# A change to a kernel

A Trainium2 kernel in raw Bass. Each change is traced through the code before it is run; then its result is given, and at the end why.

## The inputs

From the reference program:

~~~python
kernel_name = 'mk_perceiver_d1_seqx_r2_88ca54'
~~~

The reference program's inputs, by name, type and shape:

~~~text
x: float32 [8, 64, 512]
ctx_1024: float32 [8, 512, 512]
L0_xattn_w_cq: float32 [512]
L0_xattn_b_cq: float32 []
L0_xattn_w_c: float32 [512]
L0_xattn_b_c: float32 []
L0_xattn_w_q: float32 [512]
L0_xattn_b_q: float32 []
L0_xattn_W_l: float32 [512, 2048]
L0_xattn_b_l: float32 [512]
L0_attn_Wqkv_w: float32 [1536, 512]
L0_attn_Wqkv_b: float32 [1536]
L0_attn_conv_w: float32 [512, 512, 3]
L0_attn_conv_b: float32 [512]
L0_attn_out_w: float32 [512, 512]
L0_attn_out_b: float32 [512]
L0_ffn_gate_w: float32 [14, 512]
L0_ffn_w1: float32 [14, 512, 1024]
L0_ffn_b1: float32 [14, 1024]
L0_ffn_w2: float32 [14, 1024, 512]
L0_ffn_b2: float32 [14, 512]
~~~

## The kernel

This version passes the check below. Parts that the changes do not touch are left out, as marked.

~~~python
from contextlib import ExitStack
import concourse.bass as bass
from concourse import mybir
F32 = mybir.dt.float32
F32R = mybir.dt.float32r
I32 = mybir.dt.int32
U32 = mybir.dt.uint32
BF16 = mybir.dt.bfloat16
ALU = mybir.AluOpType
ACT = mybir.ActivationFunctionType
AX = mybir.AxisListType
P = 128
B, S = 8, 64
D = 512
Q = 512
KT = D // P
N = B * S
NT = N // P
# ... lines 19 to 26 left out
EPS = 1e-5
# ... lines 28 to 35 left out
def perceiver_kernel(nc, t, out):
    ctx = ExitStack()
    with ctx:
# ... lines 39 to 50 left out
        before = sb("before", [P, P])
        expert_row_i = sb("expert_row_i", [P, E], I32); over_row_i = sb("over_row_i", [P, OVER], I32)
        causal = sb("causal", [P, S])
        eps = sb("eps", [P, 1])
# ... lines 55 to 59 left out
        wcq = sb("wcq", [P, KT]); wq = sb("wq", [P, KT]); wc = sb("wc", [P, KT])
        scal = sb("scal", [P, 3]); bsum = sb("bsum", [P, 1])
# ... lines 62 to 65 left out
        x_res = sb("x_res", [P, NT, D])
# ... lines 67 to 123 left out
        slot_row_i = c2q[:, 0:P].bitcast(I32)
        over_e, over_r = (c2q[:, at:at + E * MORE] for at in (2 * P, 2 * P + P // 2))
        over_e_i, over_r_i = over_e.bitcast(I32), over_r.bitcast(I32)
        st = sb("st", [P, NT, 6]); mv = sb("mv", [P, NT, 2])
        sd = sb("sd", [P, NT]); rstd = sb("rstd", [P, NT])
# ... lines 129 to 144 left out
        slot_k = sb("slot_k", [P, 2, NT]); slot_i = sb("slot_i", [P, 2, NT], I32)
# ... lines 146 to 168 left out
        blk_f = sb("blk_f", [P, 2, MAX_BLOCKS]); blk_i = sb("blk_i", [P, 2, MAX_BLOCKS], I32)
        steps = sb("steps", [P, 4])
        np_f = sb("np_f", [P, 4]); np_s = sb("np_s", [P, 2]); pairs_i = sb("pairs_i", [P, 2], I32)
        b1_sb = sb("b1_sb", [P, 2, FT])
        banks = ctx.enter_context(nc.psum_tensor("banks", [P, 8, 512], F32))
# ... lines 174 to 182 left out
        x_in = [sem(f"x_in{n}") for n in range(NT)]
        qkv_high, qk_low, c_low = map(sem, ("qkv_high", "qk_low", "c_low"))
        wl_high, wl_low = sem("wl_high"), sem("wl_low")
        part_high = [sem(f"part_high{q}") for q in range(4)]; part_low = [sem(f"part_low{q}") for q in range(4)]
        conv_high, conv_low, pool_low, o_low = map(sem, ("conv_high", "conv_low", "pool_low", "o_low"))
        part_taken = sem("part_taken")
        q2c_taken, widths_in, score_params_in = sem("q2c_taken"), sem("widths_in"), sem("score_params_in")
# ... lines 190 to 197 left out
        normed, var_ready, root_ready = sem("normed"), sem("var_ready"), sem("root_ready")
        cT_psum, cT_ready, cw_ready = sem("cT_psum"), sem("cT_ready"), sem("cw_ready")
# ... lines 200 to 230 left out
        y_gathered = [[sem(f"y_gathered{n}_{c}") for c in range(2)] for n in range(NT)]
# ... lines 232 to 235 left out
        def tile(n):
            return slice(n * P, (n + 1) * P)
        def turn_bank(l, n):
            return TB if l == 2 else Z[n] if l == 1 or n >= 2 else (TR, CQ)[n]
# ... lines 240 to 247 left out
        def conv_half(i):
            return CONV_ORDER[i // 2], slice(2 * (i % 2), 2 * (i % 2) + 2), slice(
                KT * CONV_ORDER[i // 2] + 2 * (i % 2), KT * CONV_ORDER[i // 2] + 2 * (i % 2) + 2)
        def pieces(part, n):
            return parts_ahead[:, n - 1] if part == 0 and n else parts[:, part]
        def source(part, n):
            return (cT[:, :, tile(n)], c2qT, ccT, cqT)[part]
        def sixth(i):
            return slice(D * i // 2, D * (i + 1) // 2)
        def sixth_hi(i):
            return qkv_hi[i // 2][:, :, D * (i % 2) // 2:D * (i % 2 + 1) // 2]
        def wl_half(i):
            at = KT * WL_ORDER[i // 2] + KT * (i % 2) // 2
            return slice(at, at + KT // 2)
# ... lines 262 to 270 left out
        def _(sp):
            def load_x(n):
                sp.dma_start(x_res[:, n, :], t["x"][tile(n), :]).then_inc(x_in[n], 16)
# ... lines 274 to 322 left out
            def load_half(b, half, arrived):
                u, at = b % 2, slice(2 * half * F, 2 * (half + 1) * F)
# ... lines 325 to 360 left out
                    load_w2(2 * i + u - 2, u)
                    e = expert_of(sp, 2 * i + u)
                    sp.wait_ge(h_psum, 2 * i + u - 1)
                    sp.dma_start(w1[:, u, :].rearrange("p (k f) -> p k f", k=KT),
                                 t["w1"][bass.ds(e, 1)].rearrange("o (k p) f -> p (o k) f", p=P)) \
                        .then_inc(w1_in[u], 16)
            last = sp.value_load(pairs_i[0:1, 1:2], min_val=E // 2 - 1, max_val=MAX_BLOCKS // 2 - 1)
            for u in range(2):
                sp.wait_ge(y_psum, 2 * last + u + 1)
                load_w2(2 * last + u, u)
            for n in range(NT):
                if n < NT // 2:
                    sp.wait_ge(final_ready, n + 1)
                else:
                    sp.wait_ge(final_last, n + 1 - NT // 2)
                sp.dma_start(out[tile(n), :], got[:, n, 0, :]).then_inc(out_stored, 16)
            sp.wait_ge(out_stored, 16 * NT)
        @block.scalar
        def _(act):
# ... lines 380 to 390 stand in the diff
                    "p (k n) -> p k n", k=KT), ACT.Copy).then_inc(cT_ready, 1)
            def widen_first():
                act.wait_ge(widths_in, 32)
                act.wait_ge(cT_ready, 1)
                for k in range(KT):
                    nc.scalar.activation(cwT[:, k, tile(0)], cT[:, k, tile(0)], ACT.Identity, bias=wq[:, k:k + 1],
                                         scale=wcq[:, k:k + 1]).then_inc(cw_ready, 1)
# ... lines 398 to 403 stand in the diff
                elif part == 1:
                    act.wait_ge(c2qT_ready, n + 1)
                elif part == 2:
                    act.wait_ge(cc_ready, n + 1)
                    if n:
                        act.wait_ge(z_psum, n)
                else:
                    act.wait_ge(cqT_ready, n + 1)
                nc.scalar.activation(pieces(part, n)[:, 0], source(part, n), ACT.Copy).then_inc(part_high[part], 1)
            def exp_scores(n):
                act.wait_ge(nmax_ready, n + 1)
                if n:
                    act.wait_ge(aT_psum, n)
                nc.scalar.activation(att[:, :], SC[:, :], ACT.Exp, bias=nmax[:, n:n + 1],
                                     accum_out=asum[:, n:n + 1]).then_inc(exp_done, 1)
            def turn_weights(n):
                act.wait_ge(aT_psum, n + 1)
                if n:
                    act.wait_ge(cq_psum, n)
                nc.scalar.activation(attT[:, :, :], TR[:, :].rearrange("p (k n) -> p k n", k=KT),
                                     ACT.Copy).then_inc(aT_ready, 1)
            def exp_maxima(n):
                act.wait_ge(msub_ready, n + 1)
                nc.scalar.activation(mT[:, :, :], mT[:, :, :], ACT.Exp).then_inc(mexp_done, 1)
            def copy_c2qT(n):
                act.wait_ge(c2qT_psum, n + 1)
                nc.scalar.activation(c2qT, TR[:, :].rearrange("p (k n) -> p k n", k=KT),
                                     ACT.Copy).then_inc(c2qT_ready, 1)
            def high_qkv(i):
                if i == 0:
                    act.wait_ge(wqkv_in, 16)
                    act.wait_ge(first_psum, NT)
# ... lines 436 to 446 stand in the diff
            for n in range(2, NT):
                copy_cT(0, n)
                high_part(0, n)
            turn_weights(0)
            exp_maxima(0)
            for i in range(2, 6):
                high_wl(i)
            copy_c2qT(0)
            high_part(1, 0)
            high_part(3, 0)
            high_wl(6)
            high_wl(7)
            exp_scores(1)
            for n in range(1, NT):
                turn_weights(n)
                high_part(2, n - 1)
                exp_maxima(n)
                if n == 2:
                    for i in range(4):
                        high_qkv(i)
                copy_c2qT(n)
                high_part(1, n)
                high_part(3, n)
# ... lines 470 to 473 left out
                if n == NT - 2:
                    act.wait_ge(zero_made, 2)
                    act.dma_start(rows_dram.rearrange("(b p) d -> p b d", p=P),
                                  zero_rows.unsqueeze(1).to_broadcast([P, ROW_BLOCKS, D])).then_inc(rows_zeroed, 16)
            high_part(2, NT - 1)
            def take(g):
# ... lines 480 to 482 left out
                if what == "v":
                    nc.scalar.activation(vN[:, n, :], bank[:, :], ACT.Copy).then_inc(fill_taken, 1)
# ... lines 485 to 487 left out
                if what == "conv":
                    f = FILLS[g][2]
                    nc.scalar.activation(qT[:, f, 2 * P * n:2 * P * (n + 1)],
                                         bank[:, 0:2 * P], ACT.Identity,
                                         bias=conv_b[:, f:f + 1]).then_inc(fill_taken, 1)
                    return
                for i in range(2):
                    f = FILLS[g][2] + i
                    dst, bias = (qT if f < KT else kT)[:, f % KT, 2 * P * n:2 * P * (n + 1)], qkv_b[:, f:f + 1]
                    ins = nc.scalar.activation(dst, bank[:, 2 * P * i:2 * P * (i + 1)], ACT.Identity, bias=bias)
                ins.then_inc(fill_taken, 1)
            def exponentials(m):
# ... lines 500 to 502 left out
                nc.scalar.activation(prb[:, m % 2], sco[:, m % 2], ACT.Exp, scale=SCALE) \
                    .then_inc(pexp_done, 1)
            def copy_prT(m):
# ... lines 506 to 508 left out
                for i in range(2):
                    nc.scalar.activation(prT[:, m % 2, 4 * i:4 * i + 4, :],
                                         PT[i][:, :].rearrange("p (c n) -> p c n", n=P),
                                         ACT.Copy).then_inc(pT_ready, 1)
            def high_conv(i):
# ... lines 514 to 516 left out
                nc.scalar.activation(conv_hi[tap][:, ks, :], conv[:, tiles, :], ACT.Copy).then_inc(conv_high, 1)
            def split_ahead(b, parts):
                for k in parts:
                    act.wait_ge(ahead_in[2 * b + k // 2], 16)
                    nc.scalar.activation(ahead_hi[b][k], ahead_raw[b][k], ACT.Copy).then_inc(hi_ready, 1)
            def split_hi(u, arrived, loaded, parts):
                act.wait_ge(arrived, loaded)
                for k in parts:
                    nc.scalar.activation(w1_hi[:, u, k * F:(k + 1) * F], w1[:, u, k * F:(k + 1) * F],
                                         ACT.Copy).then_inc(hi_ready, 1)
            def exp_logits(n):
                act.wait_ge(top_ready, n + 1)
                nc.scalar.activation(lg[:, n, :], lgc[:, n, :], ACT.Exp, bias=lneg[:, n:n + 1],
                                     accum_out=lsum[:, n:n + 1]).then_inc(lexp_done, 1)
                nc.scalar.activation(top2[:, n, :], top[:, n, 0:2], ACT.Exp, bias=lneg[:, n:n + 1]) \
# ... lines 532 to 546 left out
            take(piece("qk", 1, 4))
            exponentials(1)
            take(piece("qk", 1, 6))
            copy_prT(0)
            high_conv(4)
            take(piece("v", 1))
            high_conv(5)
            take(piece("v", 2))
            copy_prT(1)
            exponentials(2)
            take(piece("v", 3))
            exponentials(3)
            copy_prT(2)
            take(piece("conv", 0, 0))
            take(piece("conv", 0, 1))
            split_ahead(0, range(2))
            copy_prT(3)
            split_ahead(0, range(2, 3))
            take(piece("conv", 0, 2))
# ... lines 566 to 572 stand in the diff
            exponentials(4)
            take(piece("conv", 1, 1))
            take(piece("conv", 1, 2))
            exponentials(5)
            copy_prT(4)
            take(piece("conv", 1, 3))
            split_ahead(1, range(1))
            exponentials(6)
            copy_prT(5)
            copy_prT(6)
            copy_cT(2, 0)
            exponentials(7)
            root(1)
            copy_prT(7)
            copy_cT(2, 1)
            split_ahead(1, range(1, 2))
            root(2)
            copy_cT(2, 2)
            root(3)
# ... lines 592 to 596 left out
            def gelu(b, u, loaded, first=False):
                act.wait_ge(hT_psum, b + 1)
                for f in range(FT):
                    if f == 0:
                        act.wait_ge(b1_in[u], loaded)
                    ins = nc.scalar.activation(hT[:, u, f, :], HT[f // 4][:, tile(f % 4)], ACT.Gelu,
                                               bias=b1_sb[:, u, f:f + 1])
# ... lines 604 to 606 left out
                if not first:
                    act.wait_ge(gelu_half, b + 1)
                    nc.scalar.activation(h_hi[u], hT[:, u, 0:G, :], ACT.Copy).then_inc(h_high, 1)
            def high_w2(b, u, loaded):
                act.wait_ge(w2_in[u], loaded)
                for i in range(CH):
                    at = slice(2 * i * D, 2 * (i + 1) * D)
                    nc.scalar.activation(w2_hi[u][i], w2[:, u, at], ACT.Copy).then_inc(w2_high, 1)
# ... lines 615 to 617 left out
            def store_y(b, u, turn=None):
                row = rows_of(act, b)
                if turn is not None:
                    act.wait_ge(y_psum, b + 3)
                    act.wait_ge(y_free[u], 16 * turn)
                    nc.scalar.activation(ysb[:, u, :], YP[:, :], ACT.Copy).then_inc(y_taken, 1)
# ... lines 624 to 642 left out
                    split_hi(u, w1_in[u], 16 * i, range(KT))
                    if u == 0:
                        high_w2(2 * i - 1, 1, 16 * i)
                    else:
                        high_w2(2 * i, 0, 16 * i + 16)
                    store_y(2 * i - 2 + u, u, i)
                    if u == 0:
                        gelu(2 * i - 1, 1, 16 * i)
                    else:
                        gelu(2 * i, 0, 16 * i + 16)
            last = act.value_load(pairs_i[0:1, 1:2], min_val=E // 2 - 1, max_val=MAX_BLOCKS // 2 - 1)
            gelu(2 * last + 1, 1, 16 * last + 16, True)
            act.wait_ge(y_free[1], 16 * last + 16)
            for c in range(2):
                act.wait_ge(half_psum, c + 1)
                nc.scalar.activation(ysb[:, 1, c * D // 2:(c + 1) * D // 2], HALF[c], ACT.Copy).then_inc(half_taken, 1)
                if c == 0:
                    act.wait_ge(lastT_psum, 2)
                    nc.scalar.activation(last_wT[:, 1], XT[:, :].rearrange("p (t n) -> p t n", t=NT),
# ... lines 662 to 667 stand in the diff
            pool.wait_ge(pool_step, 3)
            nc.gpsimd.affine_select(out=ident[:, :], in_=ident[:, :], pattern=[[-1, P]], compare_op=ALU.not_equal,
                                    fill=1.0, base=0, channel_multiplier=1).then_inc(consts, 1)
            pool.wait_ge(consts, 1)
            nc.gpsimd.affine_select(out=before[:, :], in_=before[:, :], pattern=[[1, P]], compare_op=ALU.is_gt,
                                    fill=0.0, base=0, channel_multiplier=-1).then_inc(consts, 1)
            for j in range(2):
                pool.wait_ge(consts, 2 + j)
                v = causal[S * j:S * (j + 1), :]
                nc.gpsimd.affine_select(out=v, in_=v, pattern=[[-1, S]], compare_op=ALU.is_ge, fill=MASKED,
                                        base=0, channel_multiplier=1).then_inc(consts, 1)
            pool.wait_ge(consts, 4)
            nc.gpsimd.memset(ones[:, :], 1.0).then_inc(consts, 1)
            nc.gpsimd.memset(ones_bf[:, :], 1.0).then_inc(consts, 1)
            nc.gpsimd.memset(batt[:, :, :], 0.0).then_inc(consts, 1)
# ... lines 683 to 688 stand in the diff
            for dst, src in ((qkv_b, "qkv_bT"), (conv_b, "conv_bT")):
                pool.dma_start(dst[:, :], t[src]).then_inc(params_in, 16)
            pool.dma_start(bl_row[:, :], t["b_l"].to_broadcast([P, D])).then_inc(params_in, 16)
            pool.dma_start(ob_row[:, :], t["out_b"].to_broadcast([P, D])).then_inc(params_in, 16)
            pool.dma_start(gate[:, :, :], t["gateT"].rearrange("(k p) e -> p k e", p=P)).then_inc(params_in, 16)
            pool.wait_ge(zero_made, 2)
            for i in range(3):
                pool.dma_start(b2_sb[32 * i:32 * i + E, :], t["b2"]).then_inc(params_in, 16)
            for u in range(2):
                pool.dma_start(b1_sb[:, u, :], t["b1T"][u]).then_inc(b1_in[u], 16)
            def norm_probabilities(m):
                pool.wait_ge(hrec_ready, m + 1)
                nc.gpsimd.tensor_tensor(prb[:, m % 2], prb[:, m % 2],
                                        hrec[:, m % 2, :].unsqueeze(2).to_broadcast([P, H, S]),
                                        ALU.mult).then_inc(pr_ready, 1)
            for i in range(4, 6):
                pool.wait_ge(qkv_high, i + 1)
                nc.gpsimd.tensor_tensor(wqkv_lo[:, :, sixth(i)], wqkv[:, :, sixth(i)],
                                        sixth_hi(i).bitcast(F32), ALU.subtract).then_inc(pool_low, 1)
# ... lines 708 to 740 left out
            pool.sem_inc(gather_turn, 1)
            for n in range(NT):
                for c in range(2):
                    pool.indirect_dma_start(got[:, n, c, :], None, rows_dram,
                                            bass.IndirectOffsetOnAxis(ap=slot_i[:, c, n:n + 1], axis=0)) \
                        .then_inc(y_gathered[n][c], 16)
            for n in range(NT // 2):
                pool.wait_ge(clipped, n + 1)
                nc.gpsimd.tensor_tensor(got[:, n, 0, :], got[:, n, 0, :], x_res[:, n, :], ALU.add) \
                    .then_inc(final_ready, 1)
        @block.vector
        def _(dve):
            step = [0]
            def link(ins):
                step[0] += 1
                ins.then_inc(dve_step, 1)
                dve.wait_ge(dve_step, step[0])
            def variance(n):
# ... lines 759 to 765 stand in the diff
            def norm(n):
                link(nc.vector.bn_stats(st[:, n, :], x_res[:, n, :]))
                var, r, h = mv[:, n, 1:2], rstd[:, n:n + 1], sd[:, n:n + 1]
                link(nc.vector.bn_aggr(mv[:, n, :], st[:, n, :]))
                link(nc.vector.tensor_scalar(var, var, EPS, None, ALU.add))
                link(nc.vector.tensor_scalar(r.bitcast(I32), var.bitcast(I32), -0.5, 1597463007.0, ALU.mult, ALU.add))
                scale = 1.0
                for _ in range(3):
                    link(nc.vector.tensor_scalar(h, r, r, var, ALU.mult, ALU.mult))
                    link(nc.vector.scalar_tensor_tensor(r, h, 3.0 * scale * scale, r, ALU.subtract, ALU.mult))
                    scale = -2.0 * scale ** 3
# ... lines 777 to 803 stand in the diff
                    nc.vector.tensor_scalar(cwT[:, k, tile(n)], cT[:, k, tile(n)], wcq[:, k:k + 1], wq[:, k:k + 1],
                                            ALU.mult, ALU.add).then_inc(cw_ready, 1)
            def score_maxima(n):
                dve.wait_ge(s_psum, n + 1)
                nc.vector.tensor_reduce(nmax[:, n:n + 1], SC[:, :], AX.X, ALU.max, negate=True) \
                    .then_inc(nmax_ready, 1)
            def token_sums(n):
                dve.wait_ge(r_psum, n + 1)
                dve.wait_ge(nmax_ready, n + 1)
                link(nc.vector.scalar_tensor_tensor(msum[:, n:n + 1], nmax[:, n:n + 1], -1.0, MI[:, 0:1],
                                                    ALU.mult, ALU.add))
                nc.vector.tensor_scalar(msum[:, n:n + 1], msum[:, n:n + 1], bsum[:, 0:1], None, ALU.add) \
                    .then_inc(m_ready, 1)
            def token_maxima(n):
                dve.wait_ge(mT_psum, n + 1)
                link(nc.vector.tensor_copy(mT[:, :, :], MI[0:1, P:2 * P].rearrange("p (j s) -> p j s", j=2)))
                link(nc.vector.tensor_reduce(mmax[:, :], mT[:, :, :], AX.X, ALU.max))
                nc.vector.tensor_tensor(mT[:, :, :], mT[:, :, :], mmax[:, :].unsqueeze(2).to_broadcast([1, 2, S]),
                                        ALU.subtract).then_inc(msub_ready, 1)
            def token_shares(n):
                dve.wait_ge(exp_done, n + 1)
                link(nc.vector.reciprocal(arec[:, n:n + 1], asum[:, n:n + 1]))
                dve.wait_ge(mexp_done, n + 1)
                link(nc.vector.tensor_reduce(msb[:, :], mT[:, :, :], AX.X, ALU.add))
                link(nc.vector.reciprocal(msb[:, :], msb[:, :]))
                nc.vector.tensor_tensor(mT[:, :, :], mT[:, :, :], msb[:, :].unsqueeze(2).to_broadcast([1, 2, S]),
# ... lines 830 to 841 left out
            def low_part(part, n):
                dve.wait_ge(part_high[part], n + 1)
                nc.vector.tensor_tensor(pieces(part, n)[:, 1], source(part, n), pieces(part, n)[:, 0].bitcast(F32),
                                        ALU.subtract).then_inc(part_low[part], 1)
            def low_wl(i):
                dve.wait_ge(wl_high, i + 1)
                nc.vector.tensor_tensor(wl_lo[:, wl_half(i), :], wl[:, wl_half(i), :],
                                        wl_hi[:, wl_half(i), :].bitcast(F32), ALU.subtract).then_inc(wl_low, 1)
            def low_qkv(i):
                dve.wait_ge(qkv_high, i + 1)
                nc.vector.tensor_tensor(wqkv_lo[:, :, sixth(i)], wqkv[:, :, sixth(i)],
                                        sixth_hi(i).bitcast(F32), ALU.subtract).then_inc(qk_low, 1)
            def times_batch_sum(n):
# ... lines 855 to 859 left out
                nc.vector.tensor_tensor(cqT.rearrange("p k (b s) -> p k b s", b=2),
                                        cT[:, :, tile(n)].rearrange("p k (b s) -> p k b s", b=2),
                                        q2cT[:, :, 2 * n:2 * n + 2].unsqueeze(3).to_broadcast([P, KT, 2, S]),
                                        ALU.mult).then_inc(cqT_ready, 1)
            def times_c2q(n):
                dve.wait_ge(c2qT_ready, n + 1)
                nc.vector.tensor_tensor(ccT, c2qT, cT[:, :, tile(n)], ALU.mult).then_inc(cc_ready, 1)
            def add_z(n):
                dve.wait_ge(z_psum, n + 1)
                link(nc.vector.tensor_tensor(x_res[:, n, :], Z[n][:, :], x_res[:, n, :], ALU.add))
                norm(n)
            def low_c(n):
                dve.wait_ge(cT_ready, NT + n + 1)
                nc.vector.tensor_tensor(c_lo[:, :, tile(n)], turn_bank(1, n)[:, :].rearrange("p (k n) -> p k n", k=KT),
                                        c_hi[:, :, tile(n)].bitcast(F32), ALU.subtract).then_inc(c_low, 1)
            def add_bias(n):
                dve.wait_ge(normed, n + 1)
                link(nc.vector.tensor_tensor(x_res[:, n, :], x_res[:, n, :], bl_row[:, :], ALU.add))
            def split_b2():
                low, spare = b2_sb[32:32 + E, :], c_hi[32:32 + E, 0, :]
                link(nc.vector.tensor_copy(spare, low))
# ... lines 881 to 890 stand in the diff
            low_part(0, 1)
            dve.wait_ge(score_params_in, 16 * SCORE_PARAMS)
            link(nc.vector.tensor_reduce(bsum[:, :], scal[:, :], AX.X, ALU.add))
            token_sums(0)
            low_part(0, 2)
            widen(1)
            token_maxima(0)
            low_part(0, 3)
            token_shares(0)
            norm_sums(0)
            put_shares(0)
            low_wl(2)
            low_wl(3)
            low_wl(4)
            low_wl(5)
            times_batch_sum(0)
            low_part(1, 0)
            times_c2q(0)
            low_part(3, 0)
            score_maxima(1)
            token_sums(1)
            low_wl(6)
            low_wl(7)
            for n in range(1, NT):
                token_maxima(n)
                low_part(2, n - 1)
# ... lines 917 to 928 left out
                low_part(1, n)
                times_c2q(n)
                low_part(3, n)
# ... lines 932 to 935 left out
                    dve.wait_ge(params_in, 16 * PARAMS)
                    for i in range(NT):
                        add_bias(i)
                    split_b2()
                if n == 2:
                    low_qkv(2)
                    low_qkv(3)
                if n >= 2:
                    low_c(n - 2)
            low_part(2, NT - 1)
            add_z(NT - 2)
            dve.wait_ge(consts, CONSTS)
            link(nc.vector.tensor_copy(ident_bf[:, :], ident[:, :]))
            link(nc.vector.tensor_copy(before_bf[:, :], before[:, :]))
            link(nc.vector.tensor_copy(causal_bf[:, :, :], causal[:, :].unsqueeze(1).to_broadcast([P, 8, S])))
            link(nc.vector.tensor_copy(expert_row[:, :], expert_row_i[:, :]))
            link(nc.vector.tensor_copy(over_row[:, :], over_row_i[:, :]))
            link(nc.vector.tensor_scalar(offset[:, :], expert_row[:, :], float(P), None, ALU.mult))
            link(nc.vector.tensor_scalar(beyond[:, :], expert_row[:, :], float(P * (MORE - 1)), float(P * (E - 1)),
# ... lines 955 to 961 stand in the diff
            def softmax(m):
                u = m % 2
                dve.wait_ge(sc_psum, m + 1)
                if m >= 2:
                    dve.wait_ge(pexp_done, m - 1)
                scores = PS.rearrange("p b (g k) -> p (b g) k", k=S)
                link(nc.vector.tensor_reduce(hmax[:, :], scores, AX.X, ALU.max))
                nc.vector.tensor_tensor(sco[:, u], scores, hmax[:, :].unsqueeze(2).to_broadcast([P, H, S]),
                                        ALU.subtract).then_inc(sub_ready, 1)
            def sums(m):
                dve.wait_ge(pexp_done, m + 1)
                if m >= 2:
                    dve.wait_ge(pr_ready, m - 1)
                link(nc.vector.tensor_reduce(hsum[:, m % 2, :], prb[:, m % 2], AX.X, ALU.add))
                nc.vector.reciprocal(hrec[:, m % 2, :], hsum[:, m % 2, :]).then_inc(hrec_ready, 1)
            def take_out(m):
                n = m % NT
                dve.wait_ge(o_psum, 2 * m + 2)
                for w in range(2):
                    src = out_bank(w)[:, 2 * P * w:2 * P * (w + 1)].rearrange("p (h b s) -> p h b s", h=2, b=2)
                    bias = qkv_b[:, 2 * KT + w:3 * KT:2].unsqueeze(2).unsqueeze(3).to_broadcast([P, 2, 2, S])
                    if m < NT:
                        dst = o_hi[:, w:KT:2, 2 * n:2 * n + 2, 1:S + 1]
                    else:
                        dst = cT[:, w:KT:2, tile(n)].rearrange("p h (b s) -> p h b s", b=2)
                    nc.vector.tensor_tensor(dst, src, bias, ALU.add).then_inc(o_ready, 1)
                if m >= NT:
                    return
                for w in range(2):
                    dve.wait_ge(o_ready, 2 * m + w + 1)
                    for hp in range(2):
                        k, b = w + 2 * hp, 2 * (n % 2)
                        at = 2 * P * w + P * hp
                        nc.vector.scalar_tensor_tensor(
# ... lines 996 to 998 left out
                            o_hi[:, k, 2 * n:2 * n + 2, 1:S + 1].bitcast(F32), ALU.add, ALU.subtract).then_inc(o_low, 1)
            def low_conv(i):
                dve.wait_ge(conv_high, i + 1)
                tap, ks, tiles = conv_half(i)
                nc.vector.tensor_tensor(conv_lo[:, tiles, :], conv[:, tiles, :], conv_hi[tap][:, ks, :].bitcast(F32),
                                        ALU.subtract).then_inc(conv_low, 1)
            def add_out_bias(n):
                dve.wait_ge(normed, 2 * NT)
                link(nc.vector.tensor_tensor(x_res[:, n, :], x_res[:, n, :], ob_row[:, :], ALU.add))
            def finish(n):
                dve.wait_ge(out_psum, n + 1)
                nc.vector.tensor_tensor(x_res[:, n, :], pb[(len(FILLS) + n) % 2][:, :], x_res[:, n, :], ALU.add) \
# ... lines 1011 to 1016 left out
            def choose(n):
# ... lines 1018 to 1021 left out
                link(nc.vector.tensor_tensor(oh[:, :, n, :], every.unsqueeze(1).to_broadcast([P, 2, E]),
                                             topf[:, n, :].unsqueeze(2).to_broadcast([P, 2, E]), ALU.is_equal))
# ... lines 1024 to 1046 left out
            def place(n):
# ... lines 1048 to 1051 left out
                link(nc.vector.tensor_tensor(slot_c[:, :, :], oh[:, :, n, :],
                                             slot[:, :].unsqueeze(1).to_broadcast([P, 2, E]), ALU.mult))
                link(nc.vector.tensor_reduce(slot_k[:, :, n], slot_c[:, :, :], AX.X, ALU.add))
                nc.vector.tensor_copy(slot_i[:, :, n], slot_k[:, :, n]).then_inc(slots_ready, 1)
            def place_rest():
                rest = slice(1, NT)
                pos = cnt[:, rest, 0:E]
# ... lines 1059 to 1061 left out
                link(nc.vector.scalar_tensor_tensor(a, pos, float(P), beyond[:, :].unsqueeze(1).to_broadcast(per),
                                                    ALU.is_ge, ALU.mult))
                link(nc.vector.tensor_tensor(b, pos, offset[:, :].unsqueeze(1).to_broadcast(per), ALU.add))
                link(nc.vector.tensor_tensor(b, b, a, ALU.add))
                link(nc.vector.tensor_tensor(slots_c, oh[:, :, rest, :],
                                             b.unsqueeze(1).to_broadcast([P, 2, NT - 1, E]), ALU.mult))
                link(nc.vector.tensor_reduce(slot_k[:, :, rest], slots_c, AX.X, ALU.add))
                nc.vector.tensor_copy(slot_i[:, :, rest], slot_k[:, :, rest]).then_inc(slots_ready, NT - 1)
            def list_blocks():
                upto = cnt[:, NT - 1, E:2 * E]
                link(nc.vector.tensor_tensor(more[:, :, :], upto.unsqueeze(2).to_broadcast([P, E, MORE]),
                                             level[:, :].unsqueeze(1).to_broadcast([P, E, MORE]), ALU.is_gt))
# ... lines 1074 to 1083 left out
                link(nc.vector.tensor_tensor(bm, over_row[:, :].unsqueeze(2).to_broadcast([P, OVER, E * MORE]),
                                             flat[2].unsqueeze(1).to_broadcast([P, OVER, E * MORE]), ALU.is_equal))
                for i in range(2):
                    link(nc.vector.tensor_tensor(bv, bm, flat[3 + i].unsqueeze(1).to_broadcast([P, OVER, E * MORE]),
# ... lines 1088 to 1094 left out
            def find_last():
                dve.wait_ge(blocks_ready, 1)
                for c in range(2):
# ... lines 1098 to 1100 left out
                    link(nc.vector.tensor_tensor(steps[:, :], at[1], at[0], ALU.subtract))
                    link(nc.vector.tensor_tensor(steps[:, :], steps[:, :], np_f[:, :], ALU.mult))
                    link(nc.vector.tensor_reduce(base, steps[:, :], AX.X, ALU.add))
                    link(nc.vector.tensor_scalar(base, base, float(P), float(P * first - 1), ALU.mult, ALU.add))
            def last_places():
                once = slot_k[:, :, :].unsqueeze(1).to_broadcast([P, 2, 2, NT])
                shares = wk[:, :, :].rearrange("p t c -> p c t")
                link(nc.vector.tensor_tensor(rel[:, :, :, :], once,
                                             base_slot[:, :].unsqueeze(2).unsqueeze(3).to_broadcast([P, 2, 2, NT]),
                                             ALU.subtract))
# ... lines 1111 to 1118 left out
                link(nc.vector.tensor_tensor(wgot[:, :, :], shares, ww[:, 0], ALU.subtract))
                link(nc.vector.tensor_tensor(wgot[:, :, :], wgot[:, :, :], ww[:, 1], ALU.subtract))
            def split_lo(b, u, parts, done=0):
                for i, k in enumerate(parts):
                    dve.wait_ge(hi_ready, KT * b + done + i + 1)
                    part = slice(k * F, (k + 1) * F)
                    nc.vector.tensor_tensor(w1_lo[:, u, part], w1[:, u, part], w1_hi[:, u, part].bitcast(F32),
                                            ALU.subtract).then_inc(lo_ready, 1)
            def split_lo_ahead(b, parts):
                for k in parts:
                    dve.wait_ge(hi_ready, KT * b + k + 1)
                    nc.vector.tensor_tensor(ahead[b][k], ahead_raw[b][k], ahead_hi[b][k].bitcast(F32),
                                            ALU.subtract).then_inc(lo_ready, 1)
            def take_xT(b, u):
# ... lines 1133 to 1138 left out
                nc.vector.tensor_tensor(xr[:, 1, u], turned, xr[:, 0, u].bitcast(F32), ALU.subtract) \
# ... lines 1140 to 1177 left out
            norm(0)
# ... lines 1179 to 1223 left out
            def routing_shares():
                dve.wait_ge(lexp_done, 2 * NT)
                link(nc.vector.reciprocal(lsum[:, :], lsum[:, :]))
                link(nc.vector.tensor_tensor(top2[:, :, :], top2[:, :, :], lsum[:, :].unsqueeze(2)
                                             .to_broadcast([P, NT, 2]), ALU.mult))
                link(nc.vector.tensor_reduce(wsum[:, :], top2[:, :, :], AX.X, ALU.add))
                link(nc.vector.tensor_scalar(wsum[:, :], wsum[:, :], 1e-10, None, ALU.max))
                link(nc.vector.reciprocal(wsum[:, :], wsum[:, :]))
                link(nc.vector.tensor_tensor(wk[:, :, :], top2[:, :, :], wsum[:, :].unsqueeze(2)
                                             .to_broadcast([P, NT, 2]), ALU.mult))
                link(nc.vector.tensor_tensor(wtmp[:, :, :], oh[:, 0], wk[:, :, 0:1].to_broadcast([P, NT, E]), ALU.mult))
                link(nc.vector.tensor_tensor(wsel[:, :, :], oh[:, 1], wk[:, :, 1:2].to_broadcast([P, NT, E]), ALU.mult))
# ... lines 1236 to 1241 left out
            def low_w2(b, u):
                for i in range(CH):
                    dve.wait_ge(w2_high, CH * b + i + 1)
                    at = slice(2 * i * D, 2 * (i + 1) * D)
                    nc.vector.tensor_tensor(w2_lo[:, u, at], w2[:, u, at], w2_hi[u][i].bitcast(F32), ALU.subtract) \
                        .then_inc(w2_low, 1)
            def low_h(b, u):
                dve.wait_ge(h_high, b + 1)
                nc.vector.tensor_tensor(h_lo[:, u], hT[:, u, 0:G, :], h_hi[u].bitcast(F32), ALU.subtract) \
# ... lines 1251 to 1273 left out
            nc.vector.tensor_tensor(wselT[64:ROWS3, :, :], turned[64:ROWS3], wselT[64:ROWS3, :, :].bitcast(F32),
                                    ALU.subtract).then_inc(wselT_psum, 1)
# ... lines 1276 to 1310 left out
            for n in range(NT):
                close(n)
                if n >= NT // 2:
                    y = got[:, n, 0, :]
                    dve.wait_ge(clipped, n + 1)
                    nc.vector.tensor_tensor(y, y, x_res[:, n, :], ALU.add).then_inc(final_last, 1)
        @block.tensor
        def _(pe):
            mm = nc.tensor.matmul
            def transposes(bank, src):
                for k in range(KT):
                    ins = nc.tensor.transpose(bank[:, tile(k)], src[:, tile(k)], ident[:, :])
                return ins
            def turn_normed(l, n):
                pe.wait_ge(normed, NT * l + n + 1)
                transposes(turn_bank(l, n), cn[:, n, :]).then_inc(cT_psum, 1)
# ... lines 1327 to 1337 left out
            def project(n, part, ks=range(KT)):
                pe.wait_ge(part_high[part], n + 1)
                high, low = pieces(part, n)[:, 0], pieces(part, n)[:, 1]
# ... lines 1341 to 1346 left out
                pe.wait_ge(part_low[part], n + 1)
# ... lines 1348 to 1353 left out
            def row_terms(n):
                if n:
                    pe.wait_ge(q2c_taken, n)
                else:
                    pe.wait_ge(score_params_in, 16 * SCORE_PARAMS)
                for k in range(KT):
                    ins = mm(MI[:, 0:1], cT[:, k, tile(n)], wc[:, k:k + 1], start=(k == 0), stop=(k == KT - 1))
# ... lines 1361 to 1368 left out
            def attend(n):
# ... lines 1370 to 1373 left out
                else:
                    pe.wait_ge(cT_ready, 2)
# ... lines 1376 to 1428 left out
            def fill_conv(slot, g, bank, parts):
# ... lines 1430 to 1432 left out
                if 0 in parts:
# ... lines 1434 to 1437 left out
                    for i, (tap, k) in enumerate(taps):
# ... lines 1439 to 1445 left out
                if 1 in parts:
                    pe.wait_ge(o_low, 8 * n + 8)
                    for i, (tap, k) in enumerate(taps):
# ... lines 1449 to 1451 left out
            def fill(*slot, parts=(0, 1)):
# ... lines 1453 to 1460 left out
                if what == "qk":
                    pe.wait_ge(cT_ready, NT + 2 * n + 2)
                    pe.wait_ge(qk_low, slot[2] // 2 + 1)
                    tokens = slice(2 * P * n, 2 * P * (n + 1))
# ... lines 1465 to 1486 left out
            def scores(m, half):
# ... lines 1488 to 1501 left out
                for c in range(KT):
                    for b in range(2):
                        r = 2 * half + b
                        for j in range(2):
                            rows = slice(DH * r, DH * (r + 1))
                            cols = slice(n * P + S * j, n * P + S * (j + 1))
# ... lines 1508 to 1520 left out
            def outputs(m):
                n, u = m % NT, m % 2
                pe.wait_ge(pT_ready, 2 * m + 2)
                if m >= 2 * NT - 2:
                    pe.wait_ge(cT_ready, m + 3)
# ... lines 1526 to 1556 left out
            def turn_gate(n):
                pe.wait_ge(normed, 2 * NT + n + 1)
                if n:
                    pe.wait_ge(cT_ready, 2 * NT + n)
                pe.wait_ge(o_ready, 2 * (NT + min(n + 2, NT)))
                transposes(TB, cn[:, n, :]).then_inc(cT_psum, 1)
            def gate_logits(n):
                pe.wait_ge(cT_ready, 2 * NT + n + 1)
# ... lines 1565 to 1570 left out
            def counts(n):
# ... lines 1572 to 1576 left out
                for i, own in enumerate((before_bf, ones_bf)):
# ... lines 1578 to 1684 left out
            def hidden(b, u, order=range(KT), done=0):
# ... lines 1686 to 1689 left out
                for i, k in enumerate(order):
                    i += done
                    pe.wait_ge(lo_ready, KT * b + i + 1)
                    part = slice(k * F, (k + 1) * F)
                    high = ahead_hi[b][k] if first else w1_hi[:, u, part]
                    low = ahead[b][k] if first else w1_lo[:, u, part]
                    for c in range(2):
                        at = slice(c * 512, (c + 1) * 512)
# ... lines 1698 to 1725 left out
            def split_output(onto, b, u, at, width, between=None):
# ... lines 1727 to 1731 left out
                for f in range(G):
                    if f % 2 == 0:
                        pe.wait_ge(w2_low, CH * b + f // 2 + 1)
                    cols = slice(f * D + at, f * D + at + width)
                    own = slice(f % 2 * D + at, f % 2 * D + at + width)
# ... lines 1737 to 1740 left out
            def hidden_first():
                pe.wait_ge(xT_hi, 1)
                for k in range(KT):
                    pe.wait_ge(lo_ready, k + 1)
                    for c in range(2):
                        at = slice(c * 512, (c + 1) * 512)
# ... lines 1747 to 1803 left out
            for n in range(NT):
                mm(pb[n][:, :], last_wT[:, 0, n, :], ysb[:, 0, :], start=False, stop=False, skip_group_check=True)
                for c in range(2):
                    if n == 0:
                        pe.wait_ge(half_taken, 2 + c)
                    half = slice(c * D // 2, (c + 1) * D // 2)
# ... lines 1810 to 1812 left out
_NAMES = ["x", "ctx", "ctxT", "wcqT", "wqT", "wcT", "b_cq", "b_c", "b_q", "wlT", "b_l", "wqkvT", "qkv_bT", "convT",
          "conv_bT", "woT", "out_b", "gateT", "w1", "b1T", "w2", "b2"]
def kernel(x, ctx_1024, L0_xattn_w_cq, L0_xattn_b_cq, L0_xattn_w_c, L0_xattn_b_c, L0_xattn_w_q, L0_xattn_b_q,
# ... lines 1816 to 1822 left out
    laid = {
# ... lines 1824 to 1826 left out
        "wcqT": by_feature(L0_xattn_w_cq), "wqT": by_feature(L0_xattn_w_q), "wcT": by_feature(L0_xattn_w_c),
        "b_cq": np.asarray(L0_xattn_b_cq).reshape(1, 1), "b_c": np.asarray(L0_xattn_b_c).reshape(1, 1),
        "b_q": np.asarray(L0_xattn_b_q).reshape(1, 1),
# ... lines 1830 to 1848 left out
~~~

## The check

Each version is built for the chip and then run in the instruction-level simulator with its race detector on. The run must end, and the outputs must be finite and agree with the reference within bounds. A version can fail by a data race, a semaphore race, a deadlock, NaN or inf, wrong values, a read of memory that it has not written, or a refusal by the build. The simulator fills memory that was never written with NaN and refuses most reads of bytes that still belong to an earlier tile.

## Change 1, to the kernel above

~~~diff
--- before.py
+++ after.py
@@ -380,11 +380,6 @@
             for i in range(2):
                 act.dma_start(wl[:, wl_half(i), :], t["wlT"][2 * P * i:2 * P * (i + 1), :].rearrange(
                     "(k p) n -> p k n", p=P)).then_inc(wl_first_in[i], 16)
-            for dst, src in ((wcq, "wcqT"), (wq, "wqT")):
-                act.dma_start(dst[:, :], t[src]).then_inc(widths_in, 16)
-            act.dma_start(wc[:, :], t["wcT"]).then_inc(score_params_in, 16)
-            for i, name in enumerate(("b_cq", "b_c", "b_q")):
-                act.dma_start(scal[:, i:i + 1], t[name].to_broadcast([P, 1])).then_inc(score_params_in, 16)
             def copy_cT(l, n):
                 act.wait_ge(cT_psum, NT * l + n + 1)
                 nc.scalar.activation((c_hi if l == 1 else cT)[:, :, tile(n)], turn_bank(l, n)[:, :].rearrange(
@@ -398,6 +393,19 @@
             def high_wl(i):
                 act.wait_ge(wl_in[WL_ORDER[i // 2]] if i > 1 else wl_first_in[i], 16)
                 nc.scalar.activation(wl_hi[:, wl_half(i), :], wl[:, wl_half(i), :], ACT.Copy).then_inc(wl_high, 1)
+            def high_first():
+                act.wait_ge(cT_psum, 1)
+                nc.scalar.activation(pieces(0, 0)[:, 0], turn_bank(0, 0)[:, :].rearrange("p (k n) -> p k n", k=KT),
+                                     ACT.Copy).then_inc(part_high[0], 1)
+            def first_roots():
+                act.wait_ge(var_ready, 1)
+                nc.scalar.activation(steps[:, 0:1], eps[:, 0:1], ACT.Sqrt)
+                act.wait_ge(var_ready, 2)
+                nc.scalar.activation(sd[:, 0:1], mv[:, 0, 1:2], ACT.Sqrt, bias=eps[:, 0:1]).then_inc(root_ready, 1)
+            def other_roots():
+                act.wait_ge(var_ready, 3)
+                nc.scalar.activation(sd[:, 1:NT], mv[:, 1:NT, 1], ACT.Sqrt, bias=eps[:, 0:1]).then_inc(root_ready, 1)
+                nc.scalar.activation(steps[:, 1:2], eps[:, 0:1], ACT.Exp)
             def high_part(part, n):
                 if part == 0:
                     act.wait_ge(cT_ready, n + 1)
@@ -436,11 +444,13 @@
                 elif i == 4:
                     act.wait_ge(z_psum, NT)
                 nc.scalar.activation(sixth_hi(i), wqkv[:, :, sixth(i)], ACT.Copy).then_inc(qkv_high, 1)
+            first_roots()
             high_wl(0)
+            high_wl(1)
+            high_first()
             copy_cT(0, 0)
-            high_part(0, 0)
-            high_wl(1)
             widen_first()
+            other_roots()
             copy_cT(0, 1)
             high_part(0, 1)
             exp_scores(0)
@@ -566,7 +576,7 @@
             take(piece("conv", 0, 3))
             split_ahead(0, range(3, KT))
             def root(n):
-                act.wait_ge(var_ready, n)
+                act.wait_ge(var_ready, 3 + n)
                 nc.scalar.activation(sd[:, n:n + 1], mv[:, n, 1:2], ACT.Sqrt, bias=eps[:, 0:1]) \
                     .then_inc(root_ready, 1)
             take(piece("conv", 1, 0))
@@ -662,6 +672,8 @@
                                          ACT.Copy).then_inc(half_taken, 1)
         @block.gpsimd
         def _(pool):
+            for dst, src in ((wcq, "wcqT"), (wq, "wqT")):
+                pool.dma_start(dst[:, :], t[src]).then_inc(widths_in, 16)
             nc.gpsimd.memset(ident[:, :], 0.0).then_inc(pool_step, 1)
             nc.gpsimd.memset(before[:, :], 1.0).then_inc(pool_step, 1)
             nc.gpsimd.memset(causal[:, :], 0.0).then_inc(pool_step, 1)
@@ -683,6 +695,9 @@
             nc.gpsimd.iota(expert_row_i[:, :], pattern=[[1, E]], base=0, channel_multiplier=0).then_inc(consts, 1)
             pool.wait_ge(consts, CONSTS - 1)
             nc.gpsimd.iota(over_row_i[:, :], pattern=[[1, OVER]], base=1, channel_multiplier=0).then_inc(consts, 1)
+            pool.dma_start(wc[:, :], t["wcT"]).then_inc(score_params_in, 16)
+            for i, name in enumerate(("b_cq", "b_c", "b_q")):
+                pool.dma_start(scal[:, i:i + 1], t[name].to_broadcast([P, 1])).then_inc(score_params_in, 16)
             nc.gpsimd.memset(zero_rows, 0.0).then_inc(zero_made, 1)
             nc.gpsimd.memset(b2_r[:, :].bitcast(F32), 0.0).then_inc(zero_made, 1)
             pool.wait_ge(s_psum, 1)
@@ -759,7 +774,7 @@
                 link(nc.vector.bn_stats(st[:, n, :], x_res[:, n, :]))
                 nc.vector.bn_aggr(mv[:, n, :], st[:, n, :]).then_inc(var_ready, 1)
             def norm_by_root(n):
-                dve.wait_ge(root_ready, n)
+                dve.wait_ge(root_ready, 2 + n)
                 link(nc.vector.reciprocal(rstd[:, n:n + 1], sd[:, n:n + 1]))
                 nc.vector.tensor_scalar(cn[:, n, :], x_res[:, n, :], mv[:, n, 0:1], rstd[:, n:n + 1],
                                         ALU.subtract, ALU.mult).then_inc(normed, 1)
@@ -777,27 +792,26 @@
                 link(nc.vector.tensor_scalar(r, r, 1.0 / scale, None, ALU.mult))
                 nc.vector.tensor_scalar(cn[:, n, :], x_res[:, n, :], mv[:, n, 0:1], r,
                                         ALU.subtract, ALU.mult).then_inc(normed, 1)
-            def norm_others():
-                rest = slice(1, NT)
-                var, r, h = mv[:, rest, 1], rstd[:, rest], sd[:, rest]
+            def variance_first():
+                nc.vector.memset(eps[:, :], EPS).then_inc(var_ready, 1)
+                dve.wait_ge(x_in[0], 16)
+                link(nc.vector.bn_stats(st[:, 0, :], x_res[:, 0, :]))
+                nc.vector.bn_aggr(mv[:, 0, :], st[:, 0, :]).then_inc(var_ready, 1)
+            def variance_others():
                 for n in range(1, NT):
                     dve.wait_ge(x_in[n], 16)
                     link(nc.vector.bn_stats(st[:, n, :], x_res[:, n, :]))
-                    link(nc.vector.bn_aggr(mv[:, n, :], st[:, n, :]))
-                link(nc.vector.tensor_scalar(var, var, EPS, None, ALU.add))
-                link(nc.vector.tensor_scalar(r.bitcast(I32), var.bitcast(I32), -0.5, 1597463007.0, ALU.mult, ALU.add))
-                scale = 1.0
-                for _ in range(3):
-                    link(nc.vector.tensor_tensor(h, r, r, ALU.mult))
-                    link(nc.vector.tensor_tensor(h, h, var, ALU.mult))
-                    link(nc.vector.scalar_tensor_tensor(r, h, 3.0 * scale * scale, r, ALU.subtract, ALU.mult))
-                    scale = -2.0 * scale ** 3
-                link(nc.vector.tensor_scalar(r, r, 1.0 / scale, None, ALU.mult))
+                    ins = nc.vector.bn_aggr(mv[:, n, :], st[:, n, :])
+                    if n < NT - 1:
+                        link(ins)
+                ins.then_inc(var_ready, 1)
             def normalise(n):
                 nc.vector.tensor_scalar(cn[:, n, :], x_res[:, n, :], mv[:, n, 0:1], rstd[:, n:n + 1],
                                         ALU.subtract, ALU.mult).then_inc(normed, 1)
-            dve.wait_ge(x_in[0], 16)
-            norm(0)
+            variance_first()
+            dve.wait_ge(root_ready, 1)
+            link(nc.vector.reciprocal(rstd[:, 0:1], sd[:, 0:1]))
+            normalise(0)
             def widen(n):
                 dve.wait_ge(cT_ready, n + 1)
                 for k in range(KT):
@@ -881,10 +895,16 @@
                 link(nc.vector.tensor_tensor(b2_r[32:32 + E, :], low, spare.bitcast(F32), ALU.subtract))
                 for at in (0, 64):
                     link(nc.vector.tensor_copy(b2_r[at:at + E, :], b2_sb[at:at + E, :]))
+            def low_first():
+                dve.wait_ge(part_high[0], 1)
+                nc.vector.tensor_tensor(pieces(0, 0)[:, 1], turn_bank(0, 0)[:, :].rearrange("p (k n) -> p k n", k=KT),
+                                        pieces(0, 0)[:, 0].bitcast(F32), ALU.subtract).then_inc(part_low[0], 1)
             low_wl(0)
-            low_part(0, 0)
             low_wl(1)
-            norm_others()
+            low_first()
+            variance_others()
+            dve.wait_ge(root_ready, 2)
+            link(nc.vector.reciprocal(rstd[:, 1:NT], sd[:, 1:NT]))
             for n in range(1, NT):
                 normalise(n)
             score_maxima(0)
@@ -955,7 +975,6 @@
                                          ALU.mult, ALU.add))
             link(nc.vector.tensor_scalar(level[:, :], over_row[:, 0:MORE], float(P), None, ALU.mult))
             link(nc.vector.memset(zero_bf[:, :], 0.0))
-            link(nc.vector.memset(eps[:, :], EPS))
             low_c(NT - 2)
             add_z(NT - 1)
             low_c(NT - 1)
~~~

### Trace

1. Hunks in order.
 - ACT queue: the DMAs for `wcq`, `wq`, `wc`, `scal` go away (`widths_in`, `score_params_in`).
 - New ACT helpers: `high_first` (PSUM TR to `pieces(0,0)[:,0]`, `part_high[0]`), `first_roots` and `other_roots` (`sd`, `steps`, `var_ready`, `root_ready`).
 - ACT prologue is reordered, and `high_part(0, 0)` is removed.
 - `root(n)` waits for `var_ready` 3+n.
 - Pool: width DMAs first, score DMAs after the iotas.
 - `norm_by_root` waits for `root_ready` 2+n.
 - DVE: `norm_others` becomes `variance_first` and `variance_others`; `norm(0)` becomes reciprocal plus `normalise(0)`.
 - DVE: `low_first` replaces `low_part(0, 0)`.
 - The late memset of `eps` is removed.

2. Moved DMAs. Two at 16 give `widths_in` = 32, matching `act.wait_ge(widths_in, 32)`. One `wc` plus three `scal` is the same set as before for `SCORE_PARAMS`. Could Pool block before issuing them? They precede `pool.wait_ge(s_psum, 1)`. The waits above them are on Pool's own `pool_step` and `consts`, so no cycle forms. DVE's `widen(1)` reads `wcq` behind `cT_ready` 2. That increment comes from `copy_cT(0, 1)`, issued after `widen_first`, which waited for 32.

3. `var_ready` counts. The `eps` memset gives 1. `bn_aggr` for tile 0 gives 2. In `variance_others`, tiles 1 and 2 are linked and tile 3's `bn_aggr` carries `ins.then_inc(var_ready, 1)`, giving 3. Later `variance(1..3)` gives 4, 5, 6, and `root(1..3)` waits for 4, 5, 6. All increments come from DVE, a strict FIFO, so no threshold can be met by the wrong producer. `root_ready` runs 1, 2, then 3, 4, 5; `norm_by_root(1..3)` waits for 3, 4, 5. The two counts agree.

4. Statistics. `link` on `bn_stats` orders `st` before `bn_aggr`. ACT reads `mv[:, 0, 1:2]` after 2 and `mv[:, 1:NT, 1]` after 3, when the linked aggregates 1 and 2 have also landed. `normalise(3)` reads `mv` from an unlinked `bn_aggr`, yet `dve.wait_ge(root_ready, 2)` follows ACT's wait for 3, so completion is proved. Each `reciprocal` is linked before its `rstd` is read. Values: Sqrt(var + EPS) then reciprocal is the quantity that the removed iteration approximated, and `root`/`norm_by_root` already use it. Later `norm(n)` recomputes `mv` from `bn_aggr`, so a variance now lacking its added EPS does not leak onward.

5. `eps` and `steps`. `eps` is memset as DVE's first step and read after `var_ready` 1. Removing the later memset leaves the same constant for `root`. The warming activations write `steps[:, 0:1]` and `steps[:, 1:2]` with no increment. Does this race with `find_last` writing `steps`? Long before that, DVE waits on increments of later ACT instructions such as `exp_done`, and ACT is a strict FIFO, so these writes are behind it. Nothing reads the dummy values first: `find_last` subtracts into `steps` before multiplying it. Inputs are 1e-5, so both functions are finite.

6. Deadlock walk. DVE: memset, `x_in[0]`, `var_ready` 2, wait `root_ready` 1. ACT gives it in `first_roots` without needing PE. DVE normalises tile 0, PE turns it, and `cT_psum` reaches 1. ACT runs `high_wl(0)`, `high_wl(1)`, `high_first`, `copy_cT(0,0)`, `widen_first`, then waits for `var_ready` 3. DVE meanwhile needs `wl_high` 2 and `part_high[0]` 1, both earlier on ACT, then reaches 3 using only x tiles. ACT gives `root_ready` 2, and `normalise(1)` feeds `copy_cT(0, 1)`. No cycle.

7. New early `part_high[0]`. Formerly it implied `cT_ready` 1; now it precedes the `cT` copy. Does any PE reader of `cT[:, k, tile(0)]` depend on that? `project(0, 0)` reads only `pieces`. `row_terms(0)` reads `cT`, and its printed wait is only `score_params_in`. `attend` shows `pe.wait_ge(cT_ready, 2)` in its else branch, which would cover `row_terms(0)` only if attend is issued first. The PE call order is left out, so this remains open.

8. Overwrite of TR. DVE now reads TR in `low_first`. The next visible use of TR is the attention turn behind `exp_done`. ACT's `exp_scores(0)` waits for `nmax_ready` 1, issued on DVE after `low_first`. ACT's `copy_cT(0,0)` is also earlier on ACT. Both reads therefore finish before that overwrite.

9. Operands. `low_first` takes one PSUM input and one SBUF input, which is legal on VectorE. Both halves use the view that `copy_cT` uses, so high plus low equals what `cT` holds. `part_high[0]` and `part_low[0]` stay at 1 for tile 0, and `high_part(0, 1)` makes 2.

10. Two readers of one bank. After `high_first` increments, ACT goes on to `copy_cT(0, 0)` reading TR while DVE's `low_first` may read TR. Nothing orders these two. The Trainium skill's PSUM page says ScalarE read against VectorE read in one bank and quadrant raises a collision on the chip. Each read is 512 columns. DVE first has `low_wl(1)`, 1024 fp32 elements per partition with two inputs, roughly 1.2 µs from `wl_high` 2. If `cT_psum` is already up, ACT's `high_first` and `copy_cT(0,0)` take roughly 0.6 µs each, so `low_first` begins near the copy's end. If `cT_psum` arrives late, they overlap squarely. The bytes are only read, so an ordinary data-race rule finds no conflict; whether this check counts read against read is not settled by the printed lines.

11. Weighing. Counts, waits, values and progress all close. The riskiest new access is `low_first` reading TR: its overwrite is closed by `act.wait_ge(nmax_ready, n + 1)`, while its overlap with `copy_cT(0, 0)` is a read against a read and leaves the main doubt, ahead of the unseen order before `row_terms(0)`. The forecast is a pass, with a bank conflict the likeliest failure.

Verdict before the run: it passes the check (chance of passing: 70 in 100).

### Result

The version failed with a data race.

~~~text
PsumBankConflict: PSUM bank conflict (core 0): DVE READ(banks) and the earlier Activation READ(banks) both use PSUM bank 5, partitions 0-31, and nothing orders them: the earlier instruction is Activation instruction #8 and engine DVE is only synchronized with Activation instructions through #7.
Prior Instruction I-348 : ACT Activation wait:S[cT_psum]>=1 out=[dt.float32@cT_set:[[2048, 128], [512, 4], [1, 128]]] in=[dt.float32@banks_set+2560:[[4096, 128], [1, 512]], 0, 1, 0] func=ActivationFunctionType.Copy  update:S[cT_ready]++1
Current Instruction I-1051 : DVE TensorTensor wait:S[part_high0]>=1 out=[dt.float32r@A2r_set+4096:[[8256, 128], [1, 512]]] in=[dt.float32@banks_set+2560:[[4096, 128], [1, 512]], dt.float32@A2r_set+3584:[[8256, 128], [1, 512]]] op=AluOpType.subtract  update:S[part_low0]++1
~~~

## Trying a fix

Step 10 found this fault: `I-1051`, the `low_first` subtract, and `I-348`, the `copy_cT(0, 0)` copy, both read bank 5. `part_high0` vouches only through Activation #7, while the copy is #8. DVE must also await its increment, `cT_ready` 1.

~~~diff
--- before.py
+++ after.py
@@ -898,4 +898,5 @@
             def low_first():
                 dve.wait_ge(part_high[0], 1)
+                dve.wait_ge(cT_ready, 1)
                 nc.vector.tensor_tensor(pieces(0, 0)[:, 1], turn_bank(0, 0)[:, :].rearrange("p (k n) -> p k n", k=KT),
                                         pieces(0, 0)[:, 0].bitcast(F32), ALU.subtract).then_inc(part_low[0], 1)
~~~

The copy increments `cT_ready` when it completes, so the DVE read of bank 5 then follows both Activation reads. The copy needs only `cT_psum` 1 and earlier ACT work, already satisfied by tile 0, so the wait closes no cycle. Later `cT_ready` increments come in order from ACT. No count or space changes. The remaining risk is a hidden second fault, chiefly in the left-out PE waits before `cT` reads or writes of bank 5. Chance of passing: 88 in 100.

The patched version passed the check.

The run confirms that ordering `low_first` behind `cT_ready` 1 clears the conflict and exposes no second fault in this check; the patched version was not run on a chip. It cures the fault. It gives up the overlap of `low_first` with `copy_cT(0, 0)`, while the early high part, read from PSUM, stays. A wait for `part_low[0]` before that copy could order the pair the other way; that was not run.

## Why change 1 failed

The deciding rule is in the Trainium skill's PSUM page, and the message applies it: two engines may not access one bank and quadrant at once, reads against reads included. Before the change, `low_part(0, 0)` read `cT` in SBUF, so only ACT read the bank at this point.

A run on the chip could go wrong when the reads overlap: the page gives error 1004 and mostly wrong data for colliding ScalarE and VectorE reads. Overlap here was not run.

The trace in hindsight. Step 10 found the exact pair, "Nothing orders these two", and cited the page that calls it a collision. It then assumed that "an ordinary data-race rule finds no conflict" and left open whether the check counts read against read. The section on the check lists a data race among the failures without saying whether a bank conflict counts as one; the result shows that it does. The duration estimate in that step orders nothing, since no wait stands behind it. `copy_cT(0, 0)` placed after `high_first()` and the lone `dve.wait_ge(part_high[0], 1)` were enough to forecast a failure by a bank conflict.

Step 11 ranked this unordered pair as a doubt under a pass, although no line closed it. Step 9 checked `low_first` for operand legality and values, which does not cover bank sharing.

Step 7's open question about `row_terms(0)` is no fault the runs show. The pass does not settle it for the unpatched version: with the patch `part_low[0]` comes after `cT_ready` 1, and `project` waits for `part_low`, while the PE call order is left out.

To carry over. When a change makes a second engine access a PSUM bank, list every access of the first engine to the same bank and quadrant, reads too, and check that waits order each of them before or after the new access. A wait for one instruction's increment does not cover a later access of that engine.
